# A change to a kernel

A Trainium2 kernel in raw Bass. Each change is traced through the code before it is run; then its result is given, and at the end why.

## The inputs

From the reference program:

~~~python
kernel_name = 'mk_sandwich_d1_jaxref_r4_263028'
_drawn_inputs = setup_inputs
def setup_inputs(seed: int=0):
    np.random.seed(seed)
    _w = jnp.asarray
    def _L0_attn_setup():
        import jax, jax.numpy as jnp
        import numpy as np
        B, S, DM = (2, 512, 512)
        H, KVH, HD = (16, 4, 128)
        REP = H // KVH
        ROPE_BASE = 10000.0
        EPS = 1e-06
        def _rope_tables(seq_len, dim):
            inv_freq = 1.0 / ROPE_BASE ** (jnp.arange(0, dim, 2, dtype=jnp.float32) / dim)
            t = jnp.arange(seq_len, dtype=jnp.float32)
            freqs = jnp.outer(t, inv_freq)
            emb = jnp.concatenate([freqs, freqs], -1)
            return (jnp.cos(emb), jnp.sin(emb))
        def _rotate_half(x):
            d = x.shape[-1] // 2
            return jnp.concatenate([-x[..., d:], x[..., :d]], axis=-1)
        key = jax.random.key(seed)
        k0, k1, k2, k3, k4 = jax.random.split(key, 5)
        w = lambda k, o, i: jax.random.normal(k, (o, i), jnp.float32) * (1.0 / np.sqrt(i))
        return {'x': jax.random.normal(k0, (B, S, DM), jnp.float32), 'Wq': w(k1, H * HD, DM), 'Wk': w(k2, KVH * HD, DM), 'Wv': w(k3, KVH * HD, DM), 'Wo': w(k4, DM, H * HD)}
    _L0_attn_in = _L0_attn_setup()
    def _L0_ffn_setup():
        import jax, jax.numpy as jnp
        import numpy as np
        def _sparsify_2to4(h):
            B, S, I = h.shape
            g = h.reshape(B, S, I // 4, 4)
            a = jnp.abs(g)
            _, idx = jax.lax.top_k(a, 2)
            pos = jnp.arange(4)
            mask = (pos == idx[..., 0:1]) | (pos == idx[..., 1:2])
            return (g * mask.astype(g.dtype)).reshape(B, S, I)
        key = jax.random.key(seed)
        k1, k2, k3, k4 = jax.random.split(key, 4)
        B, S, H, I = (4, 512, 512, 2048)
        x = jax.random.normal(k1, (B, S, H), dtype=jnp.float32)
        w_gate = jax.random.normal(k2, (H, I), dtype=jnp.float32) / np.sqrt(H)
        w_up = jax.random.normal(k3, (H, I), dtype=jnp.float32) / np.sqrt(H)
        w_down = jax.random.normal(k4, (I, H), dtype=jnp.float32) / np.sqrt(I)
        return {'x': x, 'w_gate': w_gate, 'w_up': w_up, 'w_down': w_down}
    _L0_ffn_in = _L0_ffn_setup()
    _d = {'L0_attn_x': _L0_attn_in['x'], 'L0_attn_Wq': _L0_attn_in['Wq'], 'L0_attn_Wk': _L0_attn_in['Wk'], 'L0_attn_Wv': _L0_attn_in['Wv'], 'L0_attn_Wo': _L0_attn_in['Wo'], 'L0_ffn_w_gate': _L0_ffn_in['w_gate'], 'L0_ffn_w_up': _L0_ffn_in['w_up'], 'L0_ffn_w_down': _L0_ffn_in['w_down']}
    _x0 = _d['L0_attn_x']
    _d['L0_attn_x'] = jax.random.normal(jax.random.fold_in(jax.random.key(seed), 1), (2, 1024, 512), dtype=_x0.dtype)
    del _x0
    return _d
def setup_inputs(seed=0):
    import zlib
    import numpy as np
    out = dict(_drawn_inputs(seed))
    spreads = {}
    factors = {}
    for name, (base, spread) in spreads.items():
        noise = np.random.default_rng([zlib.crc32(name.encode()), seed]).standard_normal(out[name].shape)
        drawn = base * np.exp(spread * noise) if base else spread * noise
        out[name] = jnp.asarray(drawn.astype(out[name].dtype))
    for name, factor in factors.items():
        out[name] = (out[name] * factor).astype(out[name].dtype)
    return out
~~~

## The kernel

This version passes the check below. Parts that the changes do not touch are left out, as marked.

~~~python
from contextlib import ExitStack
import numpy as np
import concourse.bass as bass
from concourse import mybir
ALU = mybir.AluOpType
ACT = mybir.ActivationFunctionType
F32 = mybir.dt.float32
F32R = mybir.dt.float32r
BF16 = mybir.dt.bfloat16
P = 128
B, S, DM = 2, 1024, 512
KVH, REP = 4, 4
W = 512
KT = DM // P
TT = S // P
HALF = P // 2
NU = 4
SPU = 8
EPS_LN = 1e-5
EPS_DEN = 1e-6
VP = P + 2
RING_A, RING_F = 5, 4
A_PRO, A_UNIT = 6, 10
F_PRO, F_UNIT = 8, 12
T_SLOT = NU * SPU
T_ITEM = 5 * 2 * NU
T_KV = 2 * 2 * NU
T_STEP = 2 * NU
T_STATE = 7 * NU
T_WPOOL_A = A_PRO + 9 * (NU - 1) + 4
T_WQ0 = NU - 1
T_WACT_A = A_PRO + 10 * (NU - 1) + 4
T_W_F = F_PRO + F_UNIT * (NU - 1) + 4
KINDS = ("in", "mid", "out")
def jobs(b, layer, n):
    if n is None:
        return []
    found = []
    if layer == 0:
        if b == 0 and n in (-5, -4):
            found += [("in", 0, 4 + 2 * (n + 5)), ("in", 0, 5 + 2 * (n + 5))]
        if b > 0 and n == -5:
            found.append(("out", b - 1, TT - 1))
        if b < B and 27 <= n <= 33:
            found.append(("mid", b, n - 27))
    else:
        if n == 0:
            found.append(("mid", b, TT - 1))
        if b + 1 < B and 29 <= n <= 32:
            found.append(("in", b + 1, n - 29))
        if b + 1 < B and n in (33, 34):
            found += [("in", b + 1, 4 + 2 * (n - 33)), ("in", b + 1, 5 + 2 * (n - 33))]
        if 30 <= n <= 36:
            found.append(("out", b, n - 30))
    return found
def jobs_before(b, layer, n):
    if n is None:
        return []
    if layer == 0 and n == -5:
        found = jobs(b - 1, 1, 36) if b > 0 else []
    elif layer == 1 and n == 0:
        found = jobs(b, 0, 33)
    else:
        found = jobs(b, layer, n - 1)
    return [job for job in found if job[0] != "out"]
def turned(kind, b, t):
    return b * 2 * TT + (TT if kind == "mid" else 0) + t
def item_of(m):
    return m + 5 + max(0, (m + 1) // 4 + (1 if m >= -1 else 0))
def key_item_of(m):
    return item_of(m) + 1
def build(nc, x, wq, wk, wv, wo, wg, wu, wd, cos_t, sin_t, causal, eye, out):
    with ExitStack() as ctx:
        def sb(name, shape, dtype=F32):
            return ctx.enter_context(nc.sbuf_tensor(name, shape, dtype))
        def sem(name):
            return ctx.enter_context(nc.semaphore(name))
        Xh = sb("x_hi", [P, KT, S], F32R)
        Xl = sb("x_lo", [P, KT, S], F32R)
        Y = sb("y_acc", [P, TT, DM])
        Wh = sb("w_hi", [P, 8, W], F32R)
        Wl = sb("w_lo", [P, 8, W], F32R)
        Oh = sb("wout_hi", [P, 4, W], F32R)
        Ol = sb("wout_lo", [P, 4, W], F32R)
        stage = sb("stage", [P, RING_A, W])
        big_h = sb("big_hi", [P, 2, 4, W], F32R)
        big_l = sb("big_lo", [P, 2, 4, W], F32R)
        Kh = sb("k_hi", [P, W], F32R)
        Kl = sb("k_lo", [P, W], F32R)
# ... lines 90 to 100 left out
        mask = sb("mask", [P, P])
        ident = sb("ident", [P, P])
        scr = sb("scratch", [P, 18, W])
        msk = sb("masks", [P, 6, W], BF16)
        xr = sb("x_rows", [P, 2, W])
# ... lines 106 to 108 left out
        for i, kind in enumerate(KINDS):
# ... lines 110 to 113 left out
        rot, xq, Eq, fq, vT, xk, Ek, kf, Sf, r0, Tn, of = [scr[:, i, :] for i in range(12)]
        cosb = scr[:, 12:14, :]
        sinb = scr[:, 14:16, :]
        YF = scr[:, 0:8, :]
# ... lines 118 to 121 left out
        c01, c23, pw, qw, rr, m2 = [msk[:, i, :] for i in range(6)]
        m0 = qw
        def xt_in(b, t):
            return scr[:, 4 + t, :] if b == 0 or t >= 4 else xr[:, t % 2, :]
        xn_mid = [scr[:, 0, :], scr[:, 17, :]]
        bank = [ctx.enter_context(nc.psum_tensor(f"bank{i}", [P, W], F32)) for i in range(8)]
        psS, psQ, psK, psO, psD, psY, psSt, psT = bank
        psG, psU, psYF = bank[0:2], [bank[3], bank[2]], bank[4:6]
        psX_in, psX_mid = [bank[6], bank[7]], [psK, psT]
        const_ld = sem("const_ld")
        const_ok = sem("const_ok")
        tab_ld = sem("tab_ld")
        ld_a = [sem(f"ld_a{i}") for i in range(RING_A)]
        ld_f = [sem(f"ld_f{i}") for i in range(RING_F)]
        act_w = sem("act_w")
        pool_w = sem("pool_w")
        dve_wq0 = sem("dve_wq0")
        act_wf = sem("act_wf")
        pool_wf = sem("pool_wf")
        ld_in = [sem(f"ld_in{t}") for t in range(TT)]
# ... lines 142 to 149 left out
        pe_xt = sem("pe_xt")
# ... lines 151 to 159 left out
        pe_s = sem("pe_s")
# ... lines 161 to 178 left out
        dve_sf = sem("dve_sf")
# ... lines 180 to 185 left out
        pool_fl = sem("pool_fl")
# ... lines 187 to 189 left out
        pe_u = sem("pe_u")
# ... lines 191 to 197 left out
        dve_hl = sem("dve_hl")
        yf_ok = sem("yf_ok")
        pool_hl = sem("pool_hl")
        block = ctx.enter_context(nc.Block())
        def need(eng, s, b, total, U, per_unit, k):
            if isinstance(U, int):
                k, U = k + U * per_unit, None
                if k <= 0:
                    return
                eng.wait_ge(s, b * total + k)
            else:
                assert k > 0
                eng.wait_ge(s, b * total + U * per_unit + k)
        w_of_piece_f = [0, 4, 1, 5, 2, 6, 3, 7]
        def q_tile(s, n):
            return psD if n in (-4, -2) else psQ
        def walk_a(eng, b, slot):
            for s in range(-5, 2):
                slot(b, 0, s, s)
            with eng.Fori(0, NU - 1) as U:
                for s in range(2, 2 + SPU):
                    slot(b, U, s, None)
            for s in range(2, 2 + SPU):
                slot(b, NU - 1, s, SPU * (NU - 1) + s)
# ... lines 222 to 229 left out
        def exists(n, low, high):
            return n is None or low <= n <= high
        @block.sync
        def _(sp):
            def x_in(b, t):
                if b > 0:
                    if t >= 6:
                        sp.wait_ge(dve_hl, b * 4 * NU)
                    elif t >= 4:
                        sp.wait_ge(pool_hl, b * 4 * NU)
                    elif t >= 2:
                        sp.wait_ge(pe_xt, turned("in", b, t - 2) + 1)
                    else:
                        sp.wait_ge(dve_res, b * TT)
                sp.dma_start(xt_in(b, t), x[b, t * P:(t + 1) * P, :]).then_inc(ld_in[t], 16)
            def x_mid(b, t):
                if t >= 2:
                    sp.wait_ge(dve_res, b * TT + t - 1)
                elif b > 0:
                    sp.wait_ge(pe_xt, turned("in", b, TT))
                sp.dma_start(xr[:, t % 2, :], x[b, t * P:(t + 1) * P, :]).then_inc(ld_mid[t % 2], 16)
            def tables(b):
                if b > 0:
                    sp.wait_ge(dve_hs, b * 8 * NU)
                sp.dma_start(cosb, cos_t.rearrange("p (a t) -> p a t", a=2)).then_inc(tab_ld, 16)
                sp.dma_start(sinb, sin_t.rearrange("p (a t) -> p a t", a=2)).then_inc(tab_ld, 16)
            def piece_a(b, U, i, src):
                before = i - RING_A
                r, u = before - A_PRO, U
                if i >= A_PRO and r < 0 and not (isinstance(U, int) and U == 0):
                    r, u = r + A_UNIT, U - 1
                if i < A_PRO or r < 0:
                    if before >= 0:
                        sp.wait_ge(pool_w, b * T_WPOOL_A + before + 1)
                elif r == 4:
                    sp.wait_ge(dve_wq0, b * T_WQ0 + u + 1)
                else:
                    sp.wait_ge(pool_w, b * T_WPOOL_A + A_PRO + 9 * u + (r + 1 if r < 4 else r))
                sp.dma_start(stage[:, i % RING_A, :], src).then_inc(ld_a[i % RING_A], 16)
            def unit_a(b, U, last):
                for j in range(4):
                    piece_a(b, U, A_PRO + j, wo[U, j])
                if not last:
                    for i, src in enumerate([wq[U + 1, 0], wq[U + 1, 1], wq[U + 1, 2], wq[U + 1, 3],
                                             wk[U + 1], wv[U + 1]]):
                        piece_a(b, U, A_PRO + 4 + i, src)
            def piece_f(b, U, i, src):
                if i >= RING_F:
                    sp.wait_ge(pool_wf, b * T_W_F + F_UNIT * U + i - RING_F + 1)
                sp.dma_start(stage[:, i % RING_F, :], src).then_inc(ld_f[i % RING_F], 16)
            def piece_f0(b, i):
                piece_f(b, 0, i, (wg, wu)[i % 2][0, i // 2])
            def unit_f(b, U, last):
                for j in range(4):
                    piece_f(b, U, F_PRO + j, wd[U, j])
                if not last:
                    for j in range(4):
                        piece_f(b, U, F_PRO + 4 + 2 * j, wg[U + 1, j])
                        piece_f(b, U, F_PRO + 5 + 2 * j, wu[U + 1, j])
            def store(b, t):
                sp.wait_ge(dve_out, b * TT + t + 1)
                sp.dma_start(out[b, t * P:(t + 1) * P, :], Y[:, t, :]).then_inc(st_out, 16)
            first_a = [wq[0, 0], wq[0, 1], wq[0, 2], wq[0, 3], wk[0], wv[0]]
            for t in range(4):
                x_in(0, t)
                if t == 1:
                    sp.dma_start(ident[:, :], eye).then_inc(const_ld, 16)
            for i in range(5):
                piece_a(0, 0, i, first_a[i])
                if i == 0:
                    sp.dma_start(mask[:, :], causal).then_inc(const_ld, 16)
                if i < 4:
                    x_in(0, 4 + i)
            tables(0)
            piece_a(0, 0, 5, first_a[5])
            for b in range(B):
# ... lines 306 to 309 left out
                x_mid(b, 1)
                unit_a(b, NU - 1, True)
                sp.wait_ge(pool_w, (b + 1) * T_WPOOL_A)
                for i in range(4):
                    piece_f0(b, i)
                x_mid(b, 2)
                x_mid(b, 3)
# ... lines 317 to 329 left out
                else:
                    x_in(b + 1, 0)
                    x_in(b + 1, 1)
                    unit_f(b, NU - 1, True)
                    sp.wait_ge(pool_wf, (b + 1) * T_W_F)
                    for i in range(5):
                        piece_a(b + 1, 0, i, first_a[i])
                    x_in(b + 1, 2)
                    store(b, 0)
                    x_in(b + 1, 3)
                    store(b, 1)
                    piece_a(b + 1, 0, 5, first_a[5])
                    for t in range(4, TT):
                        x_in(b + 1, t)
                    tables(b + 1)
                    for t in range(2, TT):
                        store(b, t)
            sp.wait_ge(st_out, B * TT * 16)
        @block.tensor
        def _(pe):
            def three(ps, whi, wlo, xhi, xlo, first, last):
                pe.matmul(ps, whi, xhi, start=first, stop=False, skip_group_check=True)
                pe.matmul(ps, wlo, xhi, start=False, stop=False, skip_group_check=True)
                return pe.matmul(ps, whi, xlo, start=False, stop=last, skip_group_check=True)
            def turn(kind, b, t):
                k = turned(kind, b, t)
                ps, xn = (psX_in[t % 2], xt_in(b, t)) if kind == "in" else (psX_mid[t % 2], xn_mid[t % 2])
                pe.wait_ge(dve_xn, k + 1)
                if k > 1:
                    pe.wait_ge(dve_xl, k - 1)
                if kind == "mid" and t == 0:
                    pe.wait_ge(act_vt, (b + 1) * T_STEP)
                if kind == "mid" and t == 1:
                    pe.wait_ge(dve_kvl, (b + 1) * T_KV)
                for kk in range(KT):
                    ins = pe.transpose(ps[:, kk * P:(kk + 1) * P], xn[:, kk * P:(kk + 1) * P], ident[:, :])
                ins.then_inc(pe_xt, 1)
            def project(ps, w, step):
                for kk in range(KT):
                    ins = three(ps[:, :], Wh[:, w, kk * P:(kk + 1) * P], Wl[:, w, kk * P:(kk + 1) * P],
                                Xh[:, kk, step * W:(step + 1) * W], Xl[:, kk, step * W:(step + 1) * W],
                                kk == 0, kk == KT - 1)
                return ins
            def slot_a(b, U, s, n):
                if exists(n, 1, 32):
                    m = s - 1
                    mu, ms = m // SPU, m % SPU
                    par, c = (m // 4) % 2, m % 4
# ... lines 378 to 416 left out
                if n == -1:
                    pe.wait_ge(dve_xl, turned("in", b, TT))
                if n == 0 and b > 0:
                    pe.wait_ge(yf_ok, b * (T_SLOT + 2))
                if exists(n, 0, 31):
                    if s % 4 == 0:
                        need(pe, pool_fl, b, T_ITEM, U, 10, 5 * (s // 4) + 5)
                    need(pe, dve_sf, b, T_SLOT, U, SPU, s)
                    par, c = (s // 4) % 2, s % 4
                    t = slice(c * P, (c + 1) * P)
                    ins = three(psS[:, :].rearrange("p (h t) -> p h t", h=4), Kh[:, t], Kl[:, t],
                                big_h[:, par, :, t], big_l[:, par, :, t], True, True)
                    ins.then_inc(pe_s, 1)
                for kind, jb, t in jobs_before(b, 0, n):
                    turn(kind, jb, t)
                if exists(n, 2, 33):
                    need(pe, pool_al, b, T_SLOT, U, SPU, s - 1)
                    need(pe, y_ok, b, T_SLOT + 1, U, SPU, s - 1)
                    for h in range(4):
                        if s == 2:
                            need(pe, pool_w, b, T_WPOOL_A, U, 9, A_PRO + h + 1)
                        ins = three(psY[:, :], Ah[:, h, :], Al[:, h, :], Oh[:, h, :], Ol[:, h, :], h == 0, h == 3)
                    ins.then_inc(pe_y, 1)
                if s % 4 == 0 and exists(n, 0, 28):
                    need(pe, dve_kvl, b, T_KV, U, 4, 2 * (s // 4) + 1)
                    for c in range(4):
                        ins = pe.transpose(psT[:, c * P:(c + 1) * P], kf[:, c * P:(c + 1) * P], ident[:, :])
                    ins.then_inc(pe_tr, 1)
                if exists(n, -5, 26):
                    j = (s + 1) % 4
                    if n is not None and n < -1:
                        pe.wait_ge(pool_w, b * T_WPOOL_A + j + 1)
                    elif s == 3:
                        need(pe, dve_wq0, b, T_WQ0, U, 1, 1)
                    elif 4 <= s <= 6:
                        need(pe, pool_w, b, T_WPOOL_A, U, 9, A_PRO + s + 1)
                    if n is None or n >= -1:
                        need(pe, dve_t1, b, T_ITEM, U, 10, item_of(s - 1) + 1 if s > -1 else item_of(-3) + 1)
                    elif n >= -3:
# ... lines 456 to 459 left out
                if s % 4 == 2 and exists(n, -2, 26):
                    if n is not None and n < 0:
                        pe.wait_ge(pool_w, b * T_WPOOL_A + 5)
                    elif s == 6:
                        need(pe, pool_w, b, T_WPOOL_A, U, 9, A_PRO + 8)
                    need(pe, act_vt, b, T_STEP, U, 2, (s + 2) // 4)
                    project(psK, 4, ((s + 2) // 4) % 2).then_inc(pe_kv, 1)
                if s % 4 == 3 and exists(n, -1, 27):
                    if n is not None and n < 0:
                        pe.wait_ge(pool_w, b * T_WPOOL_A + 6)
                    elif s == 7:
                        need(pe, pool_w, b, T_WPOOL_A, U, 9, A_PRO + 9)
                    need(pe, dve_t1, b, T_ITEM, U, 10, key_item_of(s - 1) + 1)
                    project(psK, 5, ((s + 1) // 4) % 2).then_inc(pe_kv, 1)
            def slot_f(b, U, s, n):
                j = s % 4
                if n == 0:
                    pe.wait_ge(dve_xl, turned("mid", b, 4))
                    pe.wait_ge(dve_sf, (b + 1) * T_SLOT)
                    pe.wait_ge(dve_t1, (b + 1) * T_ITEM)
                    pe.wait_ge(dve_a, (b + 1) * T_SLOT)
                if n == 1:
                    for kind, jb, t in jobs_before(b, 1, n):
                        turn(kind, jb, t)
                    pe.wait_ge(dve_xl, turned("mid", b, TT - 1))
                if n == 4:
                    pe.wait_ge(dve_xl, turned("mid", b, TT))
                if n == 5:
                    pe.wait_ge(y_ok, (b + 1) * (T_SLOT + 1))
                if exists(n, 0, 31):
                    if n is not None and n < 4:
                        pe.wait_ge(pool_wf, b * T_W_F + 2 * j + 2)
                    elif s >= 8 and s < 12:
                        need(pe, pool_wf, b, T_W_F, U, F_UNIT, F_PRO + 4 + 2 * j + 2)
                    need(pe, act_sg, b, T_SLOT, U, SPU, s - 1)
                    project(psG[s % 2], j, (s // 4) % 2).then_inc(pe_g, 1)
                    need(pe, dve_h, b, T_SLOT, U, SPU, s - 1)
                    project(psU[s % 2], 4 + j, (s // 4) % 2).then_inc(pe_u, 1)
                if n != 1:
                    for kind, jb, t in jobs_before(b, 1, n):
                        turn(kind, jb, t)
                if exists(n, 5, 36):
                    y = s - 5
                    d, ts = y // 4, y % 4
                    need(pe, yf_ok, b, T_SLOT + 2, U, SPU, y + 1)
                    for i in range(4):
                        if ts == 0 and i < 2:
                            need(pe, pool_hl, b, 4 * NU, U, 4, 2 * d + i + 1)
                        elif ts == 0:
                            need(pe, dve_hl, b, 4 * NU, U, 4, 2 * d + i - 1)
                        if s == 5:
                            need(pe, pool_wf, b, T_W_F, U, F_UNIT, F_PRO + i + 1)
                        ins = three(psYF[y % 2][:, :], big_h[:, d % 2, i, ts * P:(ts + 1) * P],
                                    big_l[:, d % 2, i, ts * P:(ts + 1) * P], Oh[:, i, :], Ol[:, i, :],
                                    i == 0, i == 3)
                    ins.then_inc(pe_d, 1)
            pe.wait_ge(const_ok, 1)
            for t in range(4):
                turn("in", 0, t)
            for b in range(B):
                walk_a(pe, b, slot_a)
                walk_f(pe, b, slot_f)
        @block.scalar
        def _(act):
            copy = nc.scalar.copy
            def split_x(kind, b, t):
                ps = (psX_in if kind == "in" else psX_mid)[t % 2]
                act.wait_ge(pe_xt, turned(kind, b, t) + 1)
                copy(Xh[:, :, t * P:(t + 1) * P], ps[:, :].rearrange("p (c t) -> p c t", c=KT)).then_inc(act_xh, 1)
            def raw(b, ring, lds, i, U, per_unit, total):
                slot_ = i % ring
                k = i // ring + 1
                act.wait_ge(lds[slot_], (b * total + U * (per_unit // ring) + k) * 16)
                return stage[:, slot_, :]
            def count_a(slot_):
                return sum(1 for i in range(T_WACT_A) if i % RING_A == slot_)
            def count_f(slot_):
                return sum(1 for i in range(T_W_F) if i % RING_F == slot_)
            def wsplit_a(b, U, i, dst):
                copy(dst, raw(b, RING_A, ld_a, i, U, A_UNIT, count_a(i % RING_A))).then_inc(act_w, 1)
            def wsplit_f(b, U, i, dst):
                copy(dst, raw(b, RING_F, ld_f, i, U, F_UNIT, count_f(i % RING_F))).then_inc(act_wf, 1)
            def turn_half(src):
                def to(dst):
                    copy(dst[HALF:P, :], src[0:HALF, :])
                    return copy(dst[0:HALF, :], src[HALF:P, :])
                return to
            def slot_a(b, U, s, n):
                if b == 0 and n is not None and n < 0:
                    wsplit_a(b, 0, n + 6, Wh[:, n + 6, :])
                m = s - 1
                mu, ms = m // SPU, m % SPU
# ... lines 552 to 639 left out
            def slot_f(b, U, s, n):
                j = s % 4
                if s == 5 and exists(n, 5, 29):
                    need(act, pe_g, b, T_SLOT, U, SPU, s + 1)
                    for i in range(4):
                        wsplit_f(b, U, F_PRO + i, Oh[:, i, :])
                if 5 <= s <= 8 and exists(n, 5, 28):
                    i = s - 5
                    need(act, pe_u, b, T_SLOT, U, SPU, s)
                    wsplit_f(b, U, F_PRO + 4 + 2 * i, Wh[:, i, :])
                    wsplit_f(b, U, F_PRO + 5 + 2 * i, Wh[:, 4 + i, :])
                if exists(n, 1, 32):
                    i = (s - 1) % 4
                    need(act, dve_h, b, T_SLOT, U, SPU, s)
                    need(act, dve_rank, b, T_STEP, U, 2, (s - 1) // 4)
                    nc.scalar.activation(ab[:, i, :], hid[:, i, :], ACT.Abs).then_inc(act_ab, 1)
                if exists(n, 0, 31):
                    need(act, pe_g, b, T_SLOT, U, SPU, s + 1)
                    need(act, dve_h, b, T_SLOT, U, SPU, s)
                    nc.scalar.activation(sg, psG[s % 2][:, :], ACT.Silu).then_inc(act_sg, 1)
                for job in jobs_before(b, 1, n):
                    split_x(*job)
                if j == 0 and exists(n, 4, 32):
                    d = s // 4 - 1
                    for i in range(4):
                        need(act, dve_hs, b, 8 * NU, U, 8, 4 * d + i + 1)
                        copy(big_h[:, d % 2, i, :], hid[:, i, :]).then_inc(act_hh, 1)
                if b + 1 < B and n is not None and n >= 31:
                    i = n - 31
                    act.wait_ge(pe_u, b * T_SLOT + 28 + i % 4 + 1)
                    wsplit_a(b + 1, 0, i, Wh[:, i, :])
            act.wait_ge(const_ok, 1)
            wsplit_a(0, 0, 0, Wh[:, 0, :])
            for t in range(4):
# ... lines 674 to 678 left out
        def _(dve):
            def source(kind, b, t):
                return {"in": xt_in(b, t), "mid": Y[:, t, :], "out": YF[:, t, :]}[kind]
            def count(kind, b, t, second=False):
                return (b * TT + t) * (2 if kind == "mid" else 1) + second
            def variances(todo, second=False):
                for kind, b, t in todo:
                    if kind == "in":
                        dve.wait_ge(ld_in[t], (b + 1) * 16)
                    elif kind == "out":
                        dve.wait_ge(yf_ok, b * (T_SLOT + 2) + 2 + 24 + t + 1)
                    elif second:
                        dve.wait_ge(dve_res, b * TT + t + 1)
                    else:
                        dve.wait_ge(y_ok, b * (T_SLOT + 1) + 1 + 24 + t + 1)
                    dve.bn_stats(stat[kind][:, t % 2, :], source(kind, b, t)).then_inc(dve_stat[kind], 1)
                for kind, b, t in todo:
                    dve.wait_ge(dve_stat[kind], count(kind, b, t, second) + 1)
                    dve.bn_aggr(mv[kind][:, t % 2, :], stat[kind][:, t % 2, :]).then_inc(dve_var[kind], 1)
            def normalise(kind, b, t, dst, second=False):
                k = count(kind, b, t, second)
                dve.wait_ge(pool_rs[kind], k + 1)
                dve.wait_ge(dve_var[kind], k + 1)
                return dve.tensor_scalar(dst, source(kind, b, t), mv[kind][:, t % 2, 0:1],
                                         rstd[kind][:, t % 2:t % 2 + 1], ALU.subtract, ALU.mult)
# ... lines 704 to 713 left out
            def late(todo):
                for kind, b, t in todo:
                    if kind == "out":
                        dve.wait_ge(dve_norm[kind], b * TT + t + 1)
                        dve.tensor_tensor(Y[:, t, :], YF[:, t, :], Y[:, t, :], ALU.add).then_inc(dve_out, 1)
                    else:
                        xn = xt_in(b, t) if kind == "in" else xn_mid[t % 2]
                        normalise(kind, b, t, xn, second=kind == "mid").then_inc(dve_xn, 1)
            def split_x(kind, b, t):
                ps = (psX_in if kind == "in" else psX_mid)[t % 2]
                dve.wait_ge(act_xh, turned(kind, b, t) + 1)
                dve.tensor_tensor(Xl[:, :, t * P:(t + 1) * P], ps[:, :].rearrange("p (c t) -> p c t", c=KT),
                                  Xh[:, :, t * P:(t + 1) * P].bitcast(F32), ALU.subtract).then_inc(dve_xl, 1)
            def slot_a(b, U, s, n):
                m = s - 1
                it = item_of(m)
                mu, ms = m // SPU, m % SPU
# ... lines 731 to 749 left out
                if k_item:
                    need(dve, dve_t2, b, T_ITEM, U, 10, it + 2)
                    dve.tensor_tensor(xk, xk, vT, ALU.add).then_inc(dve_x, 1)
                if exists(n, 0, 31):
                    need(dve, pe_s, b, T_SLOT, U, SPU, s + 1)
                    need(dve, pool_sl, b, T_SLOT, U, SPU, s)
                    dve.tensor_tensor(Sf.rearrange("p (h t) -> p h t", h=4),
                                      psS[:, :].rearrange("p (h t) -> p h t", h=4),
                                      mask[:, :].rearrange("p (o t) -> p o t", o=1).to_broadcast([P, 4, P]),
                                      ALU.mult).then_inc(dve_sf, 1)
                if exists(n, 1, 32) and ms < SPU - 1:
                    need(dve, act_sth, b, T_STATE, U, 7, 7 * mu + ms + 1)
# ... lines 762 to 793 left out
                    split_x(*job)
                late(todo)
                if s == 2 and exists(n, 2, 25):
                    need(dve, act_w, b, T_WACT_A, U, A_UNIT, A_PRO + 5)
                    dve.tensor_tensor(Wl[:, 0, :], stage[:, (A_PRO + 4) % RING_A, :],
                                      Wh[:, 0, :].bitcast(F32), ALU.subtract).then_inc(dve_wq0, 1)
                if n == 2:
                    dve.wait_ge(y_ok, b * (T_SLOT + 1) + 1)
                if exists(n, 2, 33):
                    need(dve, pe_y, b, T_SLOT, U, SPU, s - 1)
                    t = (s - 2) % SPU
                    dve.tensor_tensor(Y[:, t, :], psY[:, :], Y[:, t, :], ALU.add).then_inc(y_ok, 1)
                if s % 4 == 0 and exists(n, 0, 28):
                    need(dve, act_kvh, b, T_KV, U, 4, 2 * (s // 4) + 2)
                    dve.tensor_tensor(KTl[:, :, :].rearrange("p c d -> p (c d)"), psT[:, :],
                                      KTh[:, :, :].rearrange("p c d -> p (c d)").bitcast(F32), ALU.subtract).then_inc(dve_kvl, 1)
            def slot_f(b, U, s, n):
                if exists(n, 1, 32):
# ... lines 812 to 823 left out
                def pair(i, c, steps):
                    need(dve, act_ab, b, T_SLOT, U, SPU, steps)
                    dve.tensor_tensor(c, ab[:, 2 * i, :], ab[:, 2 * i + 1, :], ALU.is_ge)
                    dve.tensor_tensor(Wmax[i], ab[:, 2 * i, :], ab[:, 2 * i + 1, :], ALU.max)
                    return dve.tensor_tensor(ab[:, 2 * i, :], ab[:, 2 * i, :], ab[:, 2 * i + 1, :], ALU.min)
# ... lines 829 to 834 left out
                    def own(k):
                        need(dve, dve_self, b, SELF, U, per, k0 + k)
# ... lines 837 to 875 left out
            SELF_F = 11
            SELF = SELF_F * T_STEP
# ... lines 878 to 882 left out
            dve.wait_ge(dve_const, 2)
            dve.tensor_copy(ones[:, :], rot[:, 0:P])
            dve.tensor_copy(Vh[:, :, P:P + 1], rot[:, 0:4].rearrange("p (c o) -> p c o", o=1))
            dve.wait_ge(const_ld, 32)
            dve.tensor_copy(Vh[:, :, P + 1:P + 2], xq[:, 0:4].rearrange("p (c o) -> p c o", o=1)).then_inc(const_ok, 1)
            first = [("in", 0, t) for t in range(4)]
            variances(first[0:2])
# ... lines 890 to 903 left out
        def _(pool):
            eps_done = []
            def lo(dst, full, hi):
                return pool.tensor_tensor(dst, full, hi.bitcast(F32), ALU.subtract)
            def deviations(todo, second=False):
                for kind, b, t in todo:
                    k = (b * TT + t) * (2 if kind == "mid" else 1) + second
                    r = rstd[kind][:, t % 2:t % 2 + 1]
                    pool.wait_ge(dve_var[kind], k + 1)
                    pool.tensor_tensor(r, mv[kind][:, t % 2, 1:2], eps_ln[:, :], ALU.add).then_inc(pool_eps, 1)
                    eps_done.append(1)
                    pool.wait_ge(pool_eps, len(eps_done))
                    pool.tensor_tensor(r, r, mhalf[:, :], ALU.pow).then_inc(pool_rs[kind], 1)
            def wlo_a(b, U, i, dst, hi):
                need(pool, act_w, b, T_WACT_A, U, A_UNIT, i + 1)
                lo(dst, stage[:, i % RING_A, :], hi).then_inc(pool_w, 1)
            def wlo_f(b, U, i, dst, hi):
                need(pool, act_wf, b, T_W_F, U, F_UNIT, i + 1)
                lo(dst, stage[:, i % RING_F, :], hi).then_inc(pool_wf, 1)
            def slot_a(b, U, s, n):
                m = s - 1
                it = item_of(m)
                deviations(jobs(b, 0, n))
                deviations([job for job in jobs(b, 0, n) if job[0] == "mid"], second=True)
                if n is not None and n < 0 and b == 0:
                    wlo_a(b, 0, n + 6, Wl[:, n + 6, :], Wh[:, n + 6, :])
                if n == -1:
                    if b > 0:
                        pool.wait_ge(st_out, b * TT * 16)
                    pool.memset(Y[:, :, :], 0.0).then_inc(y_ok, 1)
                if exists(n, 0, 31):
                    need(pool, act_sh, b, T_SLOT, U, SPU, s + 1)
                    lo(Sl[:, :, :].rearrange("p h t -> p (h t)"), Sf,
                       Sh[:, :, :].rearrange("p h t -> p (h t)")).then_inc(pool_sl, 1)
                if exists(n, -4, 27):
                    par, h = ((m + 1) // 4 + 1) % 2, (m + 1) % 4
                    need(pool, act_fh, b, T_ITEM, U, 10, it + 1)
                    lo(big_l[:, par, h, :], fq, big_h[:, par, h, :]).then_inc(pool_fl, 1)
                if m % 4 == 2 and exists(n, -1, 27):
                    need(pool, act_fh, b, T_ITEM, U, 10, it + 2)
                    lo(Kl[:, :], kf, Kh[:, :]).then_inc(pool_fl, 1)
                if exists(n, 1, 32):
                    need(pool, act_ah, b, T_SLOT, U, SPU, s)
                    lo(Al[:, :, :].rearrange("p h t -> p (h t)"), of,
                       Ah[:, :, :].rearrange("p h t -> p (h t)")).then_inc(pool_al, 1)
                if s == 3 and exists(n, 2, 25):
                    wlo_a(b, U, A_PRO + 5, Wl[:, 1, :], Wh[:, 1, :])
                    wlo_a(b, U, A_PRO + 6, Wl[:, 2, :], Wh[:, 2, :])
                if s == 4 and exists(n, 2, 25):
                    wlo_a(b, U, A_PRO + 7, Wl[:, 3, :], Wh[:, 3, :])
                    wlo_a(b, U, A_PRO + 8, Wl[:, 4, :], Wh[:, 4, :])
                if s == 5 and exists(n, 2, 25):
                    wlo_a(b, U, A_PRO + 9, Wl[:, 5, :], Wh[:, 5, :])
                if s == 9 and exists(n, 2, 25):
                    for h in range(4):
                        wlo_a(b, U + 1, A_PRO + h, Ol[:, h, :], Oh[:, h, :])
                if n == 1:
                    for h in range(4):
                        wlo_a(b, 0, A_PRO + h, Ol[:, h, :], Oh[:, h, :])
                if n is not None and 28 <= n <= 31:
                    for i in (2 * (n - 28), 2 * (n - 28) + 1):
                        w = w_of_piece_f[i]
                        wlo_f(b, 0, i, Wl[:, w, :], Wh[:, w, :])
            def slot_f(b, U, s, n):
                deviations(jobs(b, 1, n))
                if s % 4 == 0 and exists(n, 4, 32):
                    d = s // 4 - 1
                    for i in range(2):
                        need(pool, act_hh, b, 8 * NU, U, 8, 4 * d + i + 1)
                        lo(big_l[:, d % 2, i, :], hid[:, i, :], big_h[:, d % 2, i, :]).then_inc(pool_hl, 1)
                deviations([job for job in jobs(b, 1, n) if job[0] == "mid"], second=True)
                if n == 1:
                    pool.wait_ge(pe_xt, turned("mid", b, TT))
                    pool.memset(YF, 0.0).then_inc(yf_ok, 2)
                if b + 1 < B and n is not None and n >= 31:
                    wlo_a(b + 1, 0, n - 31, Wl[:, n - 31, :], Wh[:, n - 31, :])
                if s == 5 and exists(n, 5, 29):
                    for i in range(4):
                        wlo_f(b, U, F_PRO + i, Ol[:, i, :], Oh[:, i, :])
                if 5 <= s <= 8 and exists(n, 5, 28):
                    i = s - 5
                    wlo_f(b, U, F_PRO + 4 + 2 * i, Wl[:, i, :], Wh[:, i, :])
                    wlo_f(b, U, F_PRO + 5 + 2 * i, Wl[:, 4 + i, :], Wh[:, 4 + i, :])
# ... lines 987 to 995 left out
_OUT = ((B, S, DM), "float32")
def kernel(L0_attn_x, L0_attn_Wq, L0_attn_Wk, L0_attn_Wv, L0_attn_Wo,
# ... lines 998 to 1000 left out
    def f(a):
        return np.ascontiguousarray(a)
# ... lines 1003 to 1024 left out
    args = [nc.dram_tensor(n, a.shape, mybir.dt.from_np(a.dtype), kind="ExternalInput").ap()
            for n, a in arrays.items()]
    shape, dtype = _OUT
    args.append(nc.dram_tensor("out", shape, mybir.dt.from_np(np.dtype(dtype)), kind="ExternalOutput").ap())
# ... lines 1029 to 1032 left out
~~~

## The check

Each version is built for the chip and then run in the instruction-level simulator with its race detector on. The run must end, and the outputs must be finite and agree with the reference within bounds. A version can fail by a data race, a semaphore race, a deadlock, NaN or inf, wrong values, a read of memory that it has not written, or a refusal by the build. The simulator fills memory that was never written with NaN and refuses most reads of bytes that still belong to an earlier tile.

## Change 1, to the kernel above

~~~diff
--- before.py
+++ after.py
@@ -27,8 +27,10 @@
 T_KV = 2 * 2 * NU
 T_STEP = 2 * NU
 T_STATE = 7 * NU
-T_WPOOL_A = A_PRO + 9 * (NU - 1) + 4
-T_WQ0 = NU - 1
+W_DVE = {0: 1, 1: 2, 4: 3}
+W_POOL = {2: 1, 3: 2, 5: 3, 6: 4, 7: 5, 8: 6, 9: 7}
+T_WPOOL_A = A_PRO + len(W_POOL) * (NU - 1) + 2
+T_WDVE = len(W_DVE) * (NU - 1) + 2
 T_WACT_A = A_PRO + 10 * (NU - 1) + 4
 T_W_F = F_PRO + F_UNIT * (NU - 1) + 4
 KINDS = ("in", "mid", "out")
@@ -122,20 +124,23 @@
         c01, c23, pw, qw, rr, m2 = [msk[:, i, :] for i in range(6)]
         m0 = qw
         def xt_in(b, t):
-            return scr[:, 4 + t, :] if b == 0 or t >= 4 else xr[:, t % 2, :]
+            if b == 0:
+                return scr[:, 4 + t, :]
+            return xr[:, t % 2, :] if t < 4 else stage[:, t - 3, :]
         xn_mid = [scr[:, 0, :], scr[:, 17, :]]
         bank = [ctx.enter_context(nc.psum_tensor(f"bank{i}", [P, W], F32)) for i in range(8)]
         psS, psQ, psK, psO, psD, psY, psSt, psT = bank
         psG, psU, psYF = bank[0:2], [bank[3], bank[2]], bank[4:6]
         psX_in, psX_mid = [bank[6], bank[7]], [psK, psT]
-        const_ld = sem("const_ld")
+        ident_ld = sem("ident_ld")
+        mask_ld = sem("mask_ld")
         const_ok = sem("const_ok")
         tab_ld = sem("tab_ld")
         ld_a = [sem(f"ld_a{i}") for i in range(RING_A)]
         ld_f = [sem(f"ld_f{i}") for i in range(RING_F)]
         act_w = sem("act_w")
         pool_w = sem("pool_w")
-        dve_wq0 = sem("dve_wq0")
+        dve_w = sem("dve_w")
         act_wf = sem("act_wf")
         pool_wf = sem("pool_wf")
         ld_in = [sem(f"ld_in{t}") for t in range(TT)]
@@ -233,10 +238,8 @@
         def _(sp):
             def x_in(b, t):
                 if b > 0:
-                    if t >= 6:
-                        sp.wait_ge(dve_hl, b * 4 * NU)
-                    elif t >= 4:
-                        sp.wait_ge(pool_hl, b * 4 * NU)
+                    if t >= 4:
+                        sp.wait_ge(pool_wf, b * T_W_F)
                     elif t >= 2:
                         sp.wait_ge(pe_xt, turned("in", b, t - 2) + 1)
                     else:
@@ -261,10 +264,12 @@
                 if i < A_PRO or r < 0:
                     if before >= 0:
                         sp.wait_ge(pool_w, b * T_WPOOL_A + before + 1)
-                elif r == 4:
-                    sp.wait_ge(dve_wq0, b * T_WQ0 + u + 1)
+                elif r in W_DVE:
+                    sp.wait_ge(dve_w, b * T_WDVE + 3 * u + W_DVE[r])
                 else:
-                    sp.wait_ge(pool_w, b * T_WPOOL_A + A_PRO + 9 * u + (r + 1 if r < 4 else r))
+                    sp.wait_ge(pool_w, b * T_WPOOL_A + A_PRO + 7 * u + W_POOL[r])
+                if b > 0 and 1 <= i <= 4:
+                    sp.wait_ge(pe_xt, turned("in", b, 3 + i) + 1)
                 sp.dma_start(stage[:, i % RING_A, :], src).then_inc(ld_a[i % RING_A], 16)
             def unit_a(b, U, last):
                 for j in range(4):
@@ -293,11 +298,11 @@
             for t in range(4):
                 x_in(0, t)
                 if t == 1:
-                    sp.dma_start(ident[:, :], eye).then_inc(const_ld, 16)
+                    sp.dma_start(ident[:, :], eye).then_inc(ident_ld, 16)
             for i in range(5):
                 piece_a(0, 0, i, first_a[i])
                 if i == 0:
-                    sp.dma_start(mask[:, :], causal).then_inc(const_ld, 16)
+                    sp.dma_start(mask[:, :], causal).then_inc(mask_ld, 16)
                 if i < 4:
                     x_in(0, 4 + i)
             tables(0)
@@ -310,6 +315,7 @@
                 x_mid(b, 1)
                 unit_a(b, NU - 1, True)
                 sp.wait_ge(pool_w, (b + 1) * T_WPOOL_A)
+                sp.wait_ge(dve_w, (b + 1) * T_WDVE)
                 for i in range(4):
                     piece_f0(b, i)
                 x_mid(b, 2)
@@ -332,17 +338,22 @@
                     x_in(b + 1, 1)
                     unit_f(b, NU - 1, True)
                     sp.wait_ge(pool_wf, (b + 1) * T_W_F)
-                    for i in range(5):
-                        piece_a(b + 1, 0, i, first_a[i])
+                    piece_a(b + 1, 0, 0, first_a[0])
                     x_in(b + 1, 2)
-                    store(b, 0)
                     x_in(b + 1, 3)
-                    store(b, 1)
-                    piece_a(b + 1, 0, 5, first_a[5])
                     for t in range(4, TT):
                         x_in(b + 1, t)
+                    store(b, 0)
+                    store(b, 1)
                     tables(b + 1)
-                    for t in range(2, TT):
+                    store(b, 2)
+                    store(b, 3)
+                    piece_a(b + 1, 0, 1, first_a[1])
+                    piece_a(b + 1, 0, 2, first_a[2])
+                    store(b, 4)
+                    for i in range(3, 6):
+                        piece_a(b + 1, 0, i, first_a[i])
+                    for t in range(5, TT):
                         store(b, t)
             sp.wait_ge(st_out, B * TT * 16)
         @block.tensor
@@ -370,7 +381,18 @@
                                 Xh[:, kk, step * W:(step + 1) * W], Xl[:, kk, step * W:(step + 1) * W],
                                 kk == 0, kk == KT - 1)
                 return ins
+            def scores(b, U, s, n):
+                if s % 4 == 0:
+                    need(pe, pool_fl, b, T_ITEM, U, 10, 5 * (s // 4) + 5)
+                need(pe, dve_sf, b, T_SLOT, U, SPU, s)
+                par, c = (s // 4) % 2, s % 4
+                t = slice(c * P, (c + 1) * P)
+                ins = three(psS[:, :].rearrange("p (h t) -> p h t", h=4), Kh[:, t], Kl[:, t],
+                            big_h[:, par, :, t], big_l[:, par, :, t], True, True)
+                ins.then_inc(pe_s, 1)
             def slot_a(b, U, s, n):
+                if exists(n, 29, 31) and n is not None:
+                    scores(b, U, s, n)
                 if exists(n, 1, 32):
                     m = s - 1
                     mu, ms = m // SPU, m % SPU
@@ -418,15 +440,8 @@
                     pe.wait_ge(dve_xl, turned("in", b, TT))
                 if n == 0 and b > 0:
                     pe.wait_ge(yf_ok, b * (T_SLOT + 2))
-                if exists(n, 0, 31):
-                    if s % 4 == 0:
-                        need(pe, pool_fl, b, T_ITEM, U, 10, 5 * (s // 4) + 5)
-                    need(pe, dve_sf, b, T_SLOT, U, SPU, s)
-                    par, c = (s // 4) % 2, s % 4
-                    t = slice(c * P, (c + 1) * P)
-                    ins = three(psS[:, :].rearrange("p (h t) -> p h t", h=4), Kh[:, t], Kl[:, t],
-                                big_h[:, par, :, t], big_l[:, par, :, t], True, True)
-                    ins.then_inc(pe_s, 1)
+                if exists(n, 0, 28):
+                    scores(b, U, s, n)
                 for kind, jb, t in jobs_before(b, 0, n):
                     turn(kind, jb, t)
                 if exists(n, 2, 33):
@@ -434,7 +449,10 @@
                     need(pe, y_ok, b, T_SLOT + 1, U, SPU, s - 1)
                     for h in range(4):
                         if s == 2:
-                            need(pe, pool_w, b, T_WPOOL_A, U, 9, A_PRO + h + 1)
+                            if h < 2:
+                                need(pe, dve_w, b, T_WDVE, U, 3, W_DVE[h])
+                            else:
+                                need(pe, pool_w, b, T_WPOOL_A, U, 7, A_PRO + W_POOL[h])
                         ins = three(psY[:, :], Ah[:, h, :], Al[:, h, :], Oh[:, h, :], Ol[:, h, :], h == 0, h == 3)
                     ins.then_inc(pe_y, 1)
                 if s % 4 == 0 and exists(n, 0, 28):
@@ -447,9 +465,9 @@
                     if n is not None and n < -1:
                         pe.wait_ge(pool_w, b * T_WPOOL_A + j + 1)
                     elif s == 3:
-                        need(pe, dve_wq0, b, T_WQ0, U, 1, 1)
+                        need(pe, dve_w, b, T_WDVE, U, 3, W_DVE[4])
                     elif 4 <= s <= 6:
-                        need(pe, pool_w, b, T_WPOOL_A, U, 9, A_PRO + s + 1)
+                        need(pe, pool_w, b, T_WPOOL_A, U, 7, A_PRO + W_POOL[s + 1])
                     if n is None or n >= -1:
                         need(pe, dve_t1, b, T_ITEM, U, 10, item_of(s - 1) + 1 if s > -1 else item_of(-3) + 1)
                     elif n >= -3:
@@ -461,14 +479,14 @@
                     if n is not None and n < 0:
                         pe.wait_ge(pool_w, b * T_WPOOL_A + 5)
                     elif s == 6:
-                        need(pe, pool_w, b, T_WPOOL_A, U, 9, A_PRO + 8)
+                        need(pe, pool_w, b, T_WPOOL_A, U, 7, A_PRO + W_POOL[8])
                     need(pe, act_vt, b, T_STEP, U, 2, (s + 2) // 4)
                     project(psK, 4, ((s + 2) // 4) % 2).then_inc(pe_kv, 1)
                 if s % 4 == 3 and exists(n, -1, 27):
                     if n is not None and n < 0:
                         pe.wait_ge(pool_w, b * T_WPOOL_A + 6)
                     elif s == 7:
-                        need(pe, pool_w, b, T_WPOOL_A, U, 9, A_PRO + 9)
+                        need(pe, pool_w, b, T_WPOOL_A, U, 7, A_PRO + W_POOL[9])
                     need(pe, dve_t1, b, T_ITEM, U, 10, key_item_of(s - 1) + 1)
                     project(psK, 5, ((s + 1) // 4) % 2).then_inc(pe_kv, 1)
             def slot_f(b, U, s, n):
@@ -479,8 +497,6 @@
                     pe.wait_ge(dve_t1, (b + 1) * T_ITEM)
                     pe.wait_ge(dve_a, (b + 1) * T_SLOT)
                 if n == 1:
-                    for kind, jb, t in jobs_before(b, 1, n):
-                        turn(kind, jb, t)
                     pe.wait_ge(dve_xl, turned("mid", b, TT - 1))
                 if n == 4:
                     pe.wait_ge(dve_xl, turned("mid", b, TT))
@@ -495,9 +511,8 @@
                     project(psG[s % 2], j, (s // 4) % 2).then_inc(pe_g, 1)
                     need(pe, dve_h, b, T_SLOT, U, SPU, s - 1)
                     project(psU[s % 2], 4 + j, (s // 4) % 2).then_inc(pe_u, 1)
-                if n != 1:
-                    for kind, jb, t in jobs_before(b, 1, n):
-                        turn(kind, jb, t)
+                for kind, jb, t in jobs_before(b, 1, n):
+                    turn(kind, jb, t)
                 if exists(n, 5, 36):
                     y = s - 5
                     d, ts = y // 4, y % 4
@@ -514,6 +529,7 @@
                                     i == 0, i == 3)
                     ins.then_inc(pe_d, 1)
             pe.wait_ge(const_ok, 1)
+            pe.wait_ge(ident_ld, 16)
             for t in range(4):
                 turn("in", 0, t)
             for b in range(B):
@@ -545,7 +561,7 @@
                     return copy(dst[0:HALF, :], src[HALF:P, :])
                 return to
             def slot_a(b, U, s, n):
-                if b == 0 and n is not None and n < 0:
+                if n is not None and n < 0:
                     wsplit_a(b, 0, n + 6, Wh[:, n + 6, :])
                 m = s - 1
                 mu, ms = m // SPU, m % SPU
@@ -664,10 +680,9 @@
                     for i in range(4):
                         need(act, dve_hs, b, 8 * NU, U, 8, 4 * d + i + 1)
                         copy(big_h[:, d % 2, i, :], hid[:, i, :]).then_inc(act_hh, 1)
-                if b + 1 < B and n is not None and n >= 31:
-                    i = n - 31
-                    act.wait_ge(pe_u, b * T_SLOT + 28 + i % 4 + 1)
-                    wsplit_a(b + 1, 0, i, Wh[:, i, :])
+                if b + 1 < B and n == 33:
+                    act.wait_ge(pe_u, (b + 1) * T_SLOT)
+                    wsplit_a(b + 1, 0, 0, Wh[:, 0, :])
             act.wait_ge(const_ok, 1)
             wsplit_a(0, 0, 0, Wh[:, 0, :])
             for t in range(4):
@@ -724,6 +739,10 @@
                 dve.wait_ge(act_xh, turned(kind, b, t) + 1)
                 dve.tensor_tensor(Xl[:, :, t * P:(t + 1) * P], ps[:, :].rearrange("p (c t) -> p c t", c=KT),
                                   Xh[:, :, t * P:(t + 1) * P].bitcast(F32), ALU.subtract).then_inc(dve_xl, 1)
+            def wlo_a(b, U, r, dst, hi):
+                need(dve, act_w, b, T_WACT_A, U, A_UNIT, A_PRO + r + 1)
+                dve.tensor_tensor(dst, stage[:, (A_PRO + r) % RING_A, :], hi.bitcast(F32),
+                                  ALU.subtract).then_inc(dve_w, 1)
             def slot_a(b, U, s, n):
                 m = s - 1
                 it = item_of(m)
@@ -750,6 +769,8 @@
                 if k_item:
                     need(dve, dve_t2, b, T_ITEM, U, 10, it + 2)
                     dve.tensor_tensor(xk, xk, vT, ALU.add).then_inc(dve_x, 1)
+                if n == 0:
+                    dve.wait_ge(mask_ld, 16)
                 if exists(n, 0, 31):
                     need(dve, pe_s, b, T_SLOT, U, SPU, s + 1)
                     need(dve, pool_sl, b, T_SLOT, U, SPU, s)
@@ -794,15 +815,19 @@
                     split_x(*job)
                 late(todo)
                 if s == 2 and exists(n, 2, 25):
-                    need(dve, act_w, b, T_WACT_A, U, A_UNIT, A_PRO + 5)
-                    dve.tensor_tensor(Wl[:, 0, :], stage[:, (A_PRO + 4) % RING_A, :],
-                                      Wh[:, 0, :].bitcast(F32), ALU.subtract).then_inc(dve_wq0, 1)
+                    wlo_a(b, U, 4, Wl[:, 0, :], Wh[:, 0, :])
                 if n == 2:
                     dve.wait_ge(y_ok, b * (T_SLOT + 1) + 1)
                 if exists(n, 2, 33):
                     need(dve, pe_y, b, T_SLOT, U, SPU, s - 1)
                     t = (s - 2) % SPU
                     dve.tensor_tensor(Y[:, t, :], psY[:, :], Y[:, t, :], ALU.add).then_inc(y_ok, 1)
+                if s == 9 and exists(n, 2, 25):
+                    for h in range(2):
+                        wlo_a(b, U + 1, h, Ol[:, h, :], Oh[:, h, :])
+                if n == 1:
+                    for h in range(2):
+                        wlo_a(b, 0, h, Ol[:, h, :], Oh[:, h, :])
                 if s % 4 == 0 and exists(n, 0, 28):
                     need(dve, act_kvh, b, T_KV, U, 4, 2 * (s // 4) + 2)
                     dve.tensor_tensor(KTl[:, :, :].rearrange("p c d -> p (c d)"), psT[:, :],
@@ -883,7 +908,6 @@
             dve.wait_ge(dve_const, 2)
             dve.tensor_copy(ones[:, :], rot[:, 0:P])
             dve.tensor_copy(Vh[:, :, P:P + 1], rot[:, 0:4].rearrange("p (c o) -> p c o", o=1))
-            dve.wait_ge(const_ld, 32)
             dve.tensor_copy(Vh[:, :, P + 1:P + 2], xq[:, 0:4].rearrange("p (c o) -> p c o", o=1)).then_inc(const_ok, 1)
             first = [("in", 0, t) for t in range(4)]
             variances(first[0:2])
@@ -925,7 +949,7 @@
                 it = item_of(m)
                 deviations(jobs(b, 0, n))
                 deviations([job for job in jobs(b, 0, n) if job[0] == "mid"], second=True)
-                if n is not None and n < 0 and b == 0:
+                if n is not None and n < 0:
                     wlo_a(b, 0, n + 6, Wl[:, n + 6, :], Wh[:, n + 6, :])
                 if n == -1:
                     if b > 0:
@@ -955,10 +979,10 @@
                 if s == 5 and exists(n, 2, 25):
                     wlo_a(b, U, A_PRO + 9, Wl[:, 5, :], Wh[:, 5, :])
                 if s == 9 and exists(n, 2, 25):
-                    for h in range(4):
+                    for h in range(2, 4):
                         wlo_a(b, U + 1, A_PRO + h, Ol[:, h, :], Oh[:, h, :])
                 if n == 1:
-                    for h in range(4):
+                    for h in range(2, 4):
                         wlo_a(b, 0, A_PRO + h, Ol[:, h, :], Oh[:, h, :])
                 if n is not None and 28 <= n <= 31:
                     for i in (2 * (n - 28), 2 * (n - 28) + 1):
@@ -975,8 +999,8 @@
                 if n == 1:
                     pool.wait_ge(pe_xt, turned("mid", b, TT))
                     pool.memset(YF, 0.0).then_inc(yf_ok, 2)
-                if b + 1 < B and n is not None and n >= 31:
-                    wlo_a(b + 1, 0, n - 31, Wl[:, n - 31, :], Wh[:, n - 31, :])
+                if b + 1 < B and n == 33:
+                    wlo_a(b + 1, 0, 0, Wl[:, 0, :], Wh[:, 0, :])
                 if s == 5 and exists(n, 5, 29):
                     for i in range(4):
                         wlo_f(b, U, F_PRO + i, Ol[:, i, :], Oh[:, i, :])
~~~

### Trace

1. Hunks in order.
   - Constants: `T_WQ0` goes; `W_DVE`, `W_POOL`, `T_WDVE` come; `T_WPOOL_A` is recounted.
   - `xt_in`: for b>0, t 4..7 sit in `stage` slots 1..4.
   - `const_ld` splits into `ident_ld` and `mask_ld`; `dve_wq0` becomes `dve_w`.
   - SP: `x_in` waits, `piece_a` waits, an extra `dve_w` wait before the F pieces, and the order of pieces, rows and stores between batches.
   - PE: `scores` is hoisted to the slot's start for n 29..31; weight waits are recounted; the slot_f n=1 turn moves after the projections; an `ident_ld` wait is added.
   - ACT and Pool: pieces 1..5 are split in n<0 for both batches, piece 0 at slot_f n=33.
   - DVE: `wlo_a` for pieces 0, 1, 4; a `mask_ld` wait at n=0; the `const_ld` wait is removed.
   - Pool: keeps wo halves 2 and 3 only.

2. Do the new counts match? `T_WPOOL_A` = 6+7·3+2 = 29. Pool makes 6 prologue pieces, 2 at n=1, then per trip s=3 (2), s=4 (2), s=5 (1), s=9 (2): 7 for each of U=0..2, total 29. `T_WDVE` = 9+2 = 11: DVE makes 2 at n=1, then one at s=2 and two at s=9, three trips, total 11. The final unit has s=2 at n=26 and s=9 at n=33, both above 25, so neither fires. Both totals agree.

3. Are the individual thresholds right? In unit 0 Pool's order is r=2,3 (7,8), 5,6 (9,10), 7,8 (11,12), 9 (13); `A_PRO + W_POOL[r]` gives the same. Unit 1's r=2 is 14 = 6+7+1. DVE's r=0,1,4 are 1,2,3, then 4,5,6. PE at s=2 takes `dve_w` for h<2 and Pool for h=2,3; s=3 takes r=4; s=4..6 take r=5..7; s=6 and s=7 take r=8 and r=9 for wk and wv. Each names the writer of the bytes it reads.

4. Does SP free the right ring slot? For i=6..9 in U=1, r=-5..-2 becomes 5..8 of u=0, all in `W_POOL`. i=10 gives r=9. i=11,12 give r=0,1 (DVE); i=13,14 give r=2,3 (Pool); i=15 gives r=4 (DVE). Every r has an entry. For U=0, i=6..10 use `before + 1` = 2..6 on `pool_w`, the prologue pieces. DVE's `(A_PRO + r) % RING_A` is independent of U, since 10 is a multiple of 5. Before the F pieces SP waits for 29 and 11 per batch, so every A reader of `stage` is finished.

5. Can x rows in `stage` collide with weights? `x_in(1, 4..7)` waits `pool_wf` ≥ 48, the whole of batch 0's F pieces (8+36+4), so slots 1..3 are free; slot 4 was last used by an A piece, covered in step 4. Piece 0 uses slot 0. Pieces 1..4 wait `pe_xt` ≥ `turned("in",1,3+i)+1`; slot i holds t=i+3, the tile named. PE's transposes read it after DVE's statistics and in-place normalise, through `dve_xn`. The removed `dve_hl` and `pool_hl` waits guarded the old scr 8..11 rows, no longer written. The collision closes.

6. Does the new SP order hang? Piece 0 follows Pool's last F piece (n=29). x rows 2 and 3 follow PE turns at n=30 and 31. Rows 4..7 follow directly, before DVE wants them at n=33 and 34. Stores 0 and 1 use outputs of n=30 and 31, tables use finished `dve_hs`, stores 2 and 3 use n=32 and 33. Pieces 1 and 2 need PE turns of t=4,5 (n=34), store 4 needs n=34, pieces 3 and 4 need t=6,7 (n=35), piece 5 needs `pool_w` +1 from Pool n=33. ACT first needs piece 1 at batch 1's n=-5. Store 7 comes after piece 5, and Pool's `st_out` wait at n=-1 stands behind its own piece 5. No cycle appears.

7. Is `Wh` overwritten while F still projects? ACT at n=33 waits `pe_u` ≥ 32 for the batch; the Trainium skill's TensorE page has matmuls completing in program order, so all F projections are over. The n<0 splits follow on ACT, and Pool's `Wl` writes follow `act_w`. PE at n=-4 wants `pool_w` 2, made by Pool at n=-5. Order holds.

8. What did `const_ld` cover? `const_ok` used to imply ident and mask. PE now waits `ident_ld` 16 before its first transpose, and DVE waits `mask_ld` 16 at n=0 before the mask multiply. No other engine reads either buffer in a printed line.

9. Does slot_f n=1 suffer from the later turn? The projections read tokens 0..511, ready at n=0. `psU[1]` is bank 2 = `psK`, last used by mid t=6, and `dve_xl` ≥ `turned("mid",b,7)` covers its readers. The t=7 turn writes bank 7, unused by `psG[1]` or `psU[1]`. ACT takes `sg` before `split_x`, so that pair makes no cycle.

10. Hoisted `scores`, n=29,30,31: s=5,6,7, so no `pool_fl` wait is due, and n=28 already took it. `dve_sf` ≥ 29 at n=29 means `psS` was read. Does any consumer treat `pe_s` as a sign that the n≥1 block is finished? `Sl` is single: Pool rewrites it after `act_sh`, ACT's `Sh` copy follows `dve_sf`, and DVE's `Sf` waits only `pe_s` and `pool_sl`. Formerly `pe_s` implied that PE's block for tile n-1 was done; now it does not for three slots. ACT's own wait before `Sh`, and the block's operands, are among the left-out lines, so the printed code decides nothing here.

11. DVE's new subtractions at s=9 and n=1: `act_w` orders `Ol` behind ACT's `Oh` copy, and the operands are SBUF slices over all partitions, the same kind as the earlier `Wl[:,0]` form. At s=9 the wait follows the Y add, with nothing later in that DVE slot for ACT to need. ACT's wo split itself is left out.

12. Weighing: the counts, the ring, the x rows in `stage` and the constants all close on printed lines. The riskiest new access in printed code is `x_in(1, 4..7)` into `stage`, closed by the `pool_wf` wait and by the `pe_xt` wait in `piece_a`. The hoisted scores remain the doubt: if ACT leans on `pe_s` alone, a data race on `Sh`/`Sl` would come first. With no printed fault, a pass is forecast.

Verdict before the run: it passes the check (chance of passing: 62 in 100).

### Result

The version passed the check.

## Why change 1 passed

A near version failed with a data race:

~~~text
RaceCondition: Single-core race (core 0)
WRITE(stage) without proper synchronization with prior op READ(stage) which is DVE instruction #418, but this WRITE is only synchronized with DVE instructions through #416. The current op is SDMA packets on HWDGE queue of SP (qSPDynamicHW) engines 0,1,2,3,4,5,6,7,8,9,10,11,12,13,14,15 (#55 on engine 0).
Prior Instruction I-6466 : DVE TensorTensor wait:S[act_w]>=R[DVE_tmp_6463] out=[dt.float32r@wout_lo_set:[[2048, 128], [1, 512]]] in=[dt.float32@stage_set+512:[[2560, 128], [1, 512]], dt.float32@wout_hi_set:[[2048, 128], [1, 512]]] op=AluOpType.subtract  update:S[dve_w]++1
[cut]
~~~

From that version to this one:

~~~diff
--- before.py
+++ after.py
@@ -49,6 +49,6 @@
         if n == 0:
             found.append(("mid", b, TT - 1))
-        if b + 1 < B and 28 <= n <= 31:
-            found.append(("in", b + 1, n - 28))
+        if b + 1 < B and 29 <= n <= 32:
+            found.append(("in", b + 1, n - 29))
         if b + 1 < B and n in (33, 34):
             found += [("in", b + 1, 4 + 2 * (n - 33)), ("in", b + 1, 5 + 2 * (n - 33))]
@@ -316,4 +316,5 @@
                 unit_a(b, NU - 1, True)
                 sp.wait_ge(pool_w, (b + 1) * T_WPOOL_A)
+                sp.wait_ge(dve_w, (b + 1) * T_WDVE)
                 for i in range(4):
                     piece_f0(b, i)
~~~

The change moves the low halves of `wo` pieces 0 and 1 from Pool to DVE, so DVE, which already read piece 4 from `stage`, now reads these two slots as well. It could break most easily where the F pieces start. `piece_f` waits only `if i >= RING_F`, so `piece_f0(b, 0)` to `piece_f0(b, 3)` rely on the waits above them. `pool_w` at 29 per batch counts Pool's reads and does not cover DVE's reads of pieces 0 and 1 in the last unit.

In the last unit pieces 0 and 1 lie in slots (6+0)%5 = 1 and (6+1)%5 = 2, which F pieces 1 and 2 overwrite. `sp.wait_ge(dve_w, (b + 1) * T_WDVE)` waits for all 3·3+2 = 11 DVE subtractions of each batch.

The near version lacks that line. The other hunk only shifts by one slot the rows 0 to 3 of the next batch, which lie in `xr`, not in `stage`. Its message names a DVE subtract reading `stage_set+512`, slot 1, writing the start of `wout_lo_set`, with `update:S[dve_w]++1`: `wlo_a` with `r` = 0 into `Ol[:, 0, :]`. The write came from SP's queue, ordered only through DVE #416, not #418. Its destination slot is not printed; it is likely `piece_f0(b, 1)`. The rule comes from the code and the message: a DMA that reuses a slot needs a wait or an explicit drain that is ordered after the reads of every engine that reads it. Before the change Pool read all these pieces, so `pool_w` alone sufficed.

The trace in hindsight. The forecast was right. Step 4 decided it: "SP waits for 29 and 11 per batch", the line whose absence raced in the near version. Recounted: 6+7·3+2 = 29, 3·3+2 = 11, F pieces 8+36+4 = 48.



Step 12 ranked `x_in(1, 4..7)` as the riskiest access; the near run points to the F pieces over DVE's reads. Step 10 and the end of step 11 rested on left-out ACT lines. The pass settles step 10's doubt about `Sh` and `Sl` for the checker only; a chip was not run.

To carry over. When part of the reading of a DMA ring is moved to another engine, check every refill of the ring, and above all a first refill without its own wait at a phase change, for a wait that is ordered after that engine's reads of the slot too.
